# FFN weight prefetch on the SP queue re-paced with a new load semaphore, and Vector-engine prologue set-up moved after the first normalisation

A Trainium2 kernel in raw Bass, reviewed for correctness before it was run.

## The reference

~~~python
import numpy as np
import jax
import jax.numpy as jnp
def _softmax(x, axis=-1):
    return jax.nn.softmax(x, axis=axis)
def _gelu(x):
    return jax.nn.gelu(x, approximate=True)
def _silu(x):
    return jax.nn.silu(x)
def _sigmoid(x):
    return jax.nn.sigmoid(x)
def _layernorm(x, axis=-1, eps=1e-05):
    m = jnp.mean(x, axis=axis, keepdims=True)
    v = jnp.var(x, axis=axis, keepdims=True)
    return (x - m) / jnp.sqrt(v + eps)
def _scatter_add(tgt, idx, src, axis=0):
    return tgt.at[idx].add(src)
def _segment_sum(src, seg, n):
    return jax.ops.segment_sum(src, seg, n)
kernel_name = 'mk_xattn_ffn_d1_seqx_r4_383a61'
def setup_inputs(seed: int=0):
    np.random.seed(seed)
    _w = jnp.asarray
    def _rec_inputs():
        import jax
        import jax.numpy as jnp
        _rk = jax.random.key(seed)
        x = -0.0005146 + 1 * jax.random.normal(jax.random.fold_in(_rk, 1), (1, 2048, 256), jnp.float32)
        _lenS = 2048 - jax.random.randint(jax.random.fold_in(_rk, 7), (1,), 0, max(1, 2048 // 4) + 1, jnp.int32)
        _lenS2 = 1601 - jax.random.randint(jax.random.fold_in(_rk, 8), (1,), 0, max(1, 1601 // 4) + 1, jnp.int32)
        _ctx_768P = jax.random.normal(jax.random.fold_in(_rk, 11), (1, 16, 192), jnp.float32)
        _ctx_768c = jax.random.dirichlet(jax.random.fold_in(_rk, 511), 0.3 * jnp.ones((16,), jnp.float32), (1, 1601))
        _ctx_768t = jnp.einsum('bsk,bkd->bsd', _ctx_768c, _ctx_768P)
        _ctx_768t = _ctx_768t * jax.lax.rsqrt(jnp.mean(jnp.square(_ctx_768t)) + 1e-12) * 0.953939
        ctx_768 = -0.00040386 + 0.999972 * (_ctx_768t + 0.3 * jax.random.normal(jax.random.fold_in(_rk, 611), (1, 1601, 192), jnp.float32))
        _validS = jnp.arange(2048)[None, :] < _lenS[:, None]
        _validS2 = jnp.arange(1601)[None, :] < _lenS2[:, None]
        _causal = jnp.tril(jnp.ones((2048, 2048), dtype=bool))
        mask_BxS2_bk0 = jnp.logical_not(jnp.broadcast_to(_validS2[:, :], (1, 1601)))
        return (x, ctx_768, mask_BxS2_bk0)
    x, ctx_768, mask_BxS2_bk0 = _rec_inputs()
    def _L0_xattn_setup():
        import jax, jax.numpy as jnp
        import numpy as np
        DIM_IN, DIM_LAT, DIM_HEAD = (192, 256, 64)
        INNER = max(DIM_LAT, DIM_IN)
        HEADS = INNER // DIM_HEAD
        SCALE = DIM_HEAD ** (-0.5)
        RMS_EPS = 1e-08
        LN_EPS = 1e-05
        def layernorm(x, g, b):
            mu = jnp.mean(x, axis=-1, keepdims=True)
            var = jnp.mean((x - mu) ** 2, axis=-1, keepdims=True)
            return (x - mu) * jax.lax.rsqrt(var + LN_EPS) * g + b
        def rmsnorm(x, gamma):
            norm = jnp.sqrt(jnp.sum(x * x, axis=-1, keepdims=True)) * x.shape[-1] ** (-0.5)
            return x / jnp.maximum(norm, RMS_EPS) * gamma
        key = jax.random.key(seed)
        ks = jax.random.split(key, 12)
        b, n, m = (4, 1024, 128)
        x = jax.random.normal(ks[0], (b, n, DIM_IN), jnp.float32)
        latents = jax.random.normal(ks[1], (b, m, DIM_LAT), jnp.float32)
        mask = jax.random.randint(ks[2], (b, n), 0, 2).astype(bool)
        s = lambda k, sh, fan: jax.random.normal(k, sh, jnp.float32) * fan ** (-0.5)
        return {'x': x, 'latents': latents, 'mask': mask, 'ln_x_g': jnp.ones((DIM_IN,), jnp.float32), 'ln_x_b': jnp.zeros((DIM_IN,), jnp.float32), 'ln_l_g': jnp.ones((DIM_LAT,), jnp.float32), 'ln_l_b': jnp.zeros((DIM_LAT,), jnp.float32), 'qn_g': jnp.ones((DIM_HEAD,), jnp.float32), 'kn_g': jnp.ones((DIM_HEAD,), jnp.float32), 'Wq': s(ks[3], (INNER, DIM_LAT), DIM_LAT), 'Wkv': s(ks[4], (2 * INNER, DIM_IN), DIM_IN), 'Wlkv': s(ks[5], (2 * INNER, DIM_LAT), DIM_LAT), 'Wo': s(ks[6], (DIM_LAT, INNER), INNER), 'bo': jnp.zeros((DIM_LAT,), jnp.float32)}
    _L0_xattn_all = _L0_xattn_setup()
    _L0_xattn_in = {k: v for k, v in _L0_xattn_all.items() if k in ('ln_x_g', 'ln_x_b', 'ln_l_g', 'ln_l_b', 'qn_g', 'kn_g', 'Wq', 'Wkv', 'Wlkv', 'Wo', 'bo')}
    del _L0_xattn_all
    def _L0_ffn_setup():
        import jax, jax.numpy as jnp
        import numpy as np
        E, H, I, K = (8, 256, 512, 2)
        B, S = (4, 512)
        key = jax.random.key(seed)
        k1, k2, k3, k4 = jax.random.split(key, 4)
        x = jax.random.normal(k1, (B, S, H), dtype=jnp.float32)
        router_w = jax.random.uniform(k2, (E, H), dtype=jnp.float32, minval=-1.0, maxval=1.0) / np.sqrt(H).astype(np.float32)
        w13 = jax.random.normal(k3, (E, H, 2 * I), dtype=jnp.float32) * 0.02
        w2 = jax.random.normal(k4, (E, I, H), dtype=jnp.float32) * 0.02
        return {'x': x, 'router_w': router_w, 'w13': w13, 'w2': w2}
    _L0_ffn_all = _L0_ffn_setup()
    _L0_ffn_in = {k: v for k, v in _L0_ffn_all.items() if k in ('router_w', 'w13', 'w2')}
    del _L0_ffn_all
    return {'x': x, 'ctx_768': ctx_768, 'mask_BxS2_bk0': mask_BxS2_bk0, 'L0_xattn_ln_x_g': _L0_xattn_in['ln_x_g'], 'L0_xattn_ln_x_b': _L0_xattn_in['ln_x_b'], 'L0_xattn_ln_l_g': _L0_xattn_in['ln_l_g'], 'L0_xattn_ln_l_b': _L0_xattn_in['ln_l_b'], 'L0_xattn_qn_g': _L0_xattn_in['qn_g'], 'L0_xattn_kn_g': _L0_xattn_in['kn_g'], 'L0_xattn_Wq': _L0_xattn_in['Wq'], 'L0_xattn_Wkv': _L0_xattn_in['Wkv'], 'L0_xattn_Wlkv': _L0_xattn_in['Wlkv'], 'L0_xattn_Wo': _L0_xattn_in['Wo'], 'L0_xattn_bo': _L0_xattn_in['bo'], 'L0_ffn_router_w': _L0_ffn_in['router_w'], 'L0_ffn_w13': _L0_ffn_in['w13'], 'L0_ffn_w2': _L0_ffn_in['w2']}
def reference(x, ctx_768, mask_BxS2_bk0, L0_xattn_ln_x_g, L0_xattn_ln_x_b, L0_xattn_ln_l_g, L0_xattn_ln_l_b, L0_xattn_qn_g, L0_xattn_kn_g, L0_xattn_Wq, L0_xattn_Wkv, L0_xattn_Wlkv, L0_xattn_Wo, L0_xattn_bo, L0_ffn_router_w, L0_ffn_w13, L0_ffn_w2):
    import jax
    import jax.numpy as jnp
    def _L0_xattn_ref(x, latents, mask, ln_x_g, ln_x_b, ln_l_g, ln_l_b, qn_g, kn_g, Wq, Wkv, Wlkv, Wo, bo):
        import jax, jax.numpy as jnp
        import numpy as np
        DIM_IN, DIM_LAT, DIM_HEAD = (192, 256, 64)
        INNER = max(DIM_LAT, DIM_IN)
        HEADS = INNER // DIM_HEAD
        SCALE = DIM_HEAD ** (-0.5)
        RMS_EPS = 1e-08
        LN_EPS = 1e-05
        def layernorm(x, g, b):
            mu = jnp.mean(x, axis=-1, keepdims=True)
            var = jnp.mean((x - mu) ** 2, axis=-1, keepdims=True)
            return (x - mu) * jax.lax.rsqrt(var + LN_EPS) * g + b
        def rmsnorm(x, gamma):
            norm = jnp.sqrt(jnp.sum(x * x, axis=-1, keepdims=True)) * x.shape[-1] ** (-0.5)
            return x / jnp.maximum(norm, RMS_EPS) * gamma
        b, n, _ = x.shape
        m = latents.shape[1]
        xn = layernorm(x, ln_x_g, ln_x_b)
        ln = layernorm(latents, ln_l_g, ln_l_b)
        q = ln @ Wq.T
        kv = jnp.concatenate([xn @ Wkv.T, ln @ Wlkv.T], axis=1)
        k, v = (kv[..., :INNER], kv[..., INNER:])
        split_heads = lambda t: t.reshape(t.shape[0], t.shape[1], HEADS, DIM_HEAD).transpose(0, 2, 1, 3)
        q, k, v = (split_heads(q), split_heads(k), split_heads(v))
        qn = rmsnorm(q, qn_g) * SCALE
        kn = rmsnorm(k, kn_g)
        attn = jnp.einsum('bhid,bhjd->bhij', qn, kn)
        full_mask = jnp.pad(mask, ((0, 0), (0, m)), constant_values=True)
        attn = jnp.where(full_mask[:, None, None, :], attn, -jnp.finfo(attn.dtype).max)
        attn = jax.nn.softmax(attn, axis=-1)
        out = jnp.einsum('bhij,bhjd->bhid', attn, v)
        out = out.transpose(0, 2, 1, 3).reshape(b, m, INNER)
        return out @ Wo.T + bo
    def _L0_ffn_ref(x, router_w, w13, w2):
        import jax, jax.numpy as jnp
        import numpy as np
        E, H, I, K = (8, 256, 512, 2)
        B, S = (4, 512)
        logits = jnp.einsum('bsh,eh->bse', x, router_w)
        probs = jax.nn.softmax(logits, axis=-1)
        weights, indices = jax.lax.top_k(probs, K)
        weights = weights / (weights.sum(axis=-1, keepdims=True) + 1e-06)
        h13 = jnp.einsum('bsh,ehi->bsei', x, w13)
        gate, up = jnp.split(h13, 2, axis=-1)
        h = jax.nn.silu(gate) * up
        y = jnp.einsum('bsei,eih->bseh', h, w2)
        y_sel = jnp.take_along_axis(y, indices[..., None], axis=2)
        return (y_sel * weights[..., None]).sum(axis=2)
    x = x + _L0_xattn_ref(ctx_768, _layernorm(x, axis=-1), mask_BxS2_bk0, L0_xattn_ln_x_g, L0_xattn_ln_x_b, L0_xattn_ln_l_g, L0_xattn_ln_l_b, L0_xattn_qn_g, L0_xattn_kn_g, L0_xattn_Wq, L0_xattn_Wkv, L0_xattn_Wlkv, L0_xattn_Wo, L0_xattn_bo)
    x = x + _L0_ffn_ref(_layernorm(x, axis=-1), L0_ffn_router_w, L0_ffn_w13, L0_ffn_w2)
    return x
_drawn_inputs = setup_inputs
def setup_inputs(seed=0):
    import zlib
    import numpy as np
    out = dict(_drawn_inputs(seed))
    spreads = {'L0_xattn_ln_x_g': (1.0, 0.6),
     'L0_xattn_ln_x_b': (0.0, 0.374),
     'L0_xattn_ln_l_g': (1.0, 0.536),
     'L0_xattn_ln_l_b': (0.0, 0.1),
     'L0_xattn_qn_g': (1.0, 0.6),
     'L0_xattn_kn_g': (1.0, 0.6),
     'L0_xattn_bo': (0.0, 0.1)}
    factors = {'L0_ffn_router_w': 3.806, 'L0_ffn_w13': 3.305, 'L0_ffn_w2': 3.298}
    for name, (base, spread) in spreads.items():
        noise = np.random.default_rng([zlib.crc32(name.encode()), seed]).standard_normal(out[name].shape)
        drawn = base * np.exp(spread * noise) if base else spread * noise
        out[name] = jnp.asarray(drawn.astype(out[name].dtype))
    for name, factor in factors.items():
        out[name] = (out[name] * factor).astype(out[name].dtype)
    return out
~~~

## The kernel before

This version passed the check below.

Parts that the change does not touch are left out, as marked.

~~~python
import concourse.bass as bass
from concourse import mybir
from contextlib import ExitStack
F32 = mybir.dt.float32
F32R = mybir.dt.float32r
I32 = mybir.dt.int32
U32 = mybir.dt.uint32
U8 = mybir.dt.uint8
ALU = mybir.AluOpType
ACT = mybir.ActivationFunctionType
AX = mybir.AxisListType.X
P = 128
TOK, DIM = 2048, 256
CTX, CIN = 1601, 192
H, D = 4, 64
E, I = 8, 512
NT = TOK // P
NC = -(-CTX // P)
NK = NC + NT
KEYS = NK * P
A = D + 2
QB = 4
NB = NT // QB
VW = 2 * D + 1
NP = (NK + 1) // 2
NG = -(-KEYS // 512)
PIECE = KEYS // NG
assert PIECE * NG == KEYS
NM = QB * NG
ROWS = 2 * TOK
BLK = P
NBLK = (ROWS - E) // BLK + E
EW = (DIM // P) * 2 * I + (I // P) * DIM
WC = 256
BIG = 1e30
SCALE = D ** -0.5
LN_EPS = 1e-5
RMS_EPS = 1e-8
class Step:
# ... lines 40 to 44 left out
    @property
    def half(self):
        return self.off // 2 if self.i is None else self.i + self.off // 2
    @property
    def par(self):
        return self.off % 2
    def back(self, k):
        return Step(self.i, self.off - k)
def run_steps(eng, lo, hi, body):
    if (hi - lo) % 2 or hi - lo < 4 or lo < 5:
        body(Step(None, lo))
# ... lines 56 to 61 left out
def build(nc, x, ctx_in, mask, ln_x_g, ln_x_b, ln_l_g, ln_l_b, qn_g, kn_g, w_lat, w_ctx, wo_t, bo,
          router_t, w13, w2, out):
    xln_d = nc.dram_tensor("xln_d", [TOK, DIM], F32, kind="Internal").ap()
    v_d = nc.dram_tensor("v_d", [H, P, NK, VW], F32, kind="Internal").ap()
    wsp_d = nc.dram_tensor("wsp_d", [4 * E, P, EW // 2], F32, kind="Internal").ap()
    stack = ExitStack()
    def sb(name, shape, dt=F32, at=stack):
        return at.enter_context(nc.sbuf_tensor(name, shape, dt))
    def bank(name, n=1, at=stack):
        return at.enter_context(nc.psum_tensor(name, [P, n, 512], F32))
    with stack:
        names = {}
        def sem(name):
            if name not in names:
                names[name] = stack.enter_context(nc.semaphore(name))
# ... lines 77 to 124 left out
        V = sb("V", [P, 2, NK, VW], F32R, at=t1)
# ... lines 126 to 128 left out
        PT = sb("PT", [P, 3, 2, QB * P], at=part)
# ... lines 130 to 162 left out
        U = sb("U", [P, P], at=t2)
# ... lines 164 to 170 left out
        M = sb("M", [P, NT, E], at=t2)
# ... lines 172 to 181 left out
        G = sb("G", [P, 2 * NT, NBLK + 1], at=t2)
# ... lines 183 to 190 left out
        W = sb("W", [P, E, 2, EW], F32R)
# ... lines 192 to 215 left out
        M_BANKS = [bM[:, i, :] for i in range(2)]
        FIRST_BANKS = M_BANKS + [bS[i][:, k, :] for i in range(2) for k in range(2)]
# ... lines 218 to 222 left out
        def _(sp):
# ... lines 224 to 226 left out
            sp.wait_ge(sem("ctx_pad"), 1)
            sp.dma_start(ctxt[0:CTX - (NC - 1) * P, NC - 1, :], ctx_in[(NC - 1) * P:CTX, :])\
                .then_inc(sem("ctx_in_l"), 16)
            sp.dma_start(xall[:], x.rearrange("(t p) d -> p t d", p=P)).then_inc(sem("x_in"), 16)
            sp.dma_start(wl[:], w_lat.rearrange("(k p) n -> p k n", p=P)).then_inc(sem("wl_in"), 16)
            def v_store(s):
                sp.wait_ge(sem("v_lo"), s.v + 1)
                sp.dma_start(v_d[:, :, s.v, :].rearrange("h p c -> p h c"), Vs[:, s.par, :, :].bitcast(F32))\
                    .then_inc(sem(f"v_st{s.par}"), 16)
            run_steps(sp, 0, NK, v_store)
            def v_load(h):
                sp.dma_start(V[:, h % 2, :, :].bitcast(F32), v_d[h]).then_inc(sem(f"v_in{h % 2}"), 16)
# ... lines 239 to 245 left out
            NCH = EW // WC
# ... lines 247 to 260 left out
            for j in range(2):
                sp.sem_inc(sem(f"wst{j}"), 32)
            def store(e, i, ch):
                sp.wait_ge(sem("wsplit"), NCH * i + ch + 1)
                for part, buf in enumerate((whi[:, ch % 2, :].bitcast(F32), wraw[:, ch % 2, :])):
                    half, c = divmod(ch, NCH // 2)
                    sp.dma_start(wsp_d[4 * e + 2 * part + half, :, c * WC:(c + 1) * WC], buf).then_inc(sem(f"wst{ch % 2}"), 16)
                sp.wait_ge(sem(f"wst{ch % 2}"), 32 * (NCH // 2 * i + ch // 2) + 64)
            def expert_split(e, last):
# ... lines 270 to 273 left out
            EH = E // H
            for h in range(H):
                if h < H - 1:
                    with sp.Fori(0, EH) as i:
                        expert_split(EH * h + i, False)
                else:
                    for e in range(EH * h, E):
                        expert_split(e, e == E - 1)
                if h + 2 < H:
                    sp.wait_ge(sem("pv"), 3 + NP * NB * (h + 1))
                    v_load(h + 2)
            sp.wait_ge(sem("o_ev"), UNITS + 1)
            sp.dma_start(bob[:], bo.partition_broadcast(P)).then_inc(sem("c_bo"), 16)
            sp.dma_start(wot[:], wo_t.rearrange("(k p) n -> p k n", p=P)).then_inc(sem("c_wo"), 16)
            sp.dma_start(rt[:], router_t.rearrange("(k p) n -> p k n", p=P)).then_inc(sem("c_rt"), 16)
            xt = x.rearrange("(t p) d -> t p d", p=P)
            ot = out[0:TOK, :].rearrange("(t p) d -> t p d", p=P)
            xlt = xln_d.rearrange("(t p) d -> t p d", p=P)
            def load_x(s):
                sp.dma_start(xin[:, s.par, :], xt[s.v, :, :]).then_inc(sem(f"xin{s.par}"), 16)
            def io(s, more):
                sp.wait_ge(sem("x2"), s.v + 1)
                sp.dma_start(ot[s.v, :, :], x2[:, s.par, :]).then_inc(sem(f"ox{s.par}"), 16)
                if more:
                    load_x(s.back(-2))
                sp.wait_ge(sem("x3"), s.v + 1)
                sp.dma_start(xlt[s.v, :, :], x3[:, s.par, :]).then_inc(sem(f"ol{s.par}"), 16)
            Wq = W[:].rearrange("p e t (h c) -> p (e t h) c", h=2)
            def load_w(s):
                if not (s.i is None and s.off < 1):
                    b = s.back(1)
                    sp.wait_ge(sem(f"we{b.par}"), 16 * b.half + 16)
                    sp.sem_inc(sem("w_in"), 1)
                sp.dma_start(Wq[:, s.v, :].bitcast(F32), wsp_d[s.v, :, :]).then_inc(sem(f"we{s.par}"), 16)
            def tile_io(s, more):
                io(s, more)
                load_w(s)
            load_x(Step(None, 0))
            load_x(Step(None, 1))
            run_steps(sp, 0, NT - 2, lambda s: tile_io(s, True))
            for t in (NT - 2, NT - 1):
                tile_io(Step(None, t), False)
            sp.wait_ge(sem("zrow"), 1)
            sp.dma_start(out[TOK:TOK + BLK, :], zrow[:]).then_inc(sem("pad_out"), 16)
            for j in range(2):
                sp.wait_ge(sem(f"ox{j}"), NT // 2 * 16)
                sp.wait_ge(sem(f"ol{j}"), NT // 2 * 16)
            sp.wait_ge(sem("pad_out"), 16)
            sp.sem_inc(sem("rows_out"), 1)
            for t in range(NT, NT + 4):
                load_w(Step(None, t))
            sp.wait_ge(sem("routed"), 1)
            run_steps(sp, NT + 4, 4 * E, load_w)
            sp.wait_ge(sem(f"we{(4 * E - 1) % 2}"), 2 * E * 16)
            sp.sem_inc(sem("w_in"), 1)
        @block.gpsimd
        def _(pool):
            def held():
                pool.sem_inc(sem("pool_held"), 1)
            pool.memset(ident[:], 0.0).then_inc(sem("id0"), 1)
            pool.memset(ctxt[:, NC - 1, :], 0.0).then_inc(sem("ctx_pad"), 1)
            pool.memset(mcol[:], 0.0).then_inc(sem("mc0"), 1)
            pool.wait_ge(sem("id0"), 1)
            pool.affine_select(out=ident[:], in_=ident[:], compare_op=ALU.not_equal, fill=1.0, base=0,
                               pattern=[[-1, P]], channel_multiplier=1).then_inc(sem("ident"), 1)
            pool.memset(knat[:, :, :, D:D + 1], -1.0).then_inc(sem("kn0"), 1)
            pool.memset(Vs[:, :, :, D:D + 1].bitcast(F32), 1.0).then_inc(sem("v1"), 1)
            pool.memset(qnat[:, :, D:D + 1], 0.0).then_inc(sem("qn0"), 1)
            pool.memset(qnat[:, :, D + 1:D + 2], 1.0).then_inc(sem("qn0"), 1)
            pool.wait_ge(sem("ident"), 1)
            pool.wait_ge(sem("ctx_pad"), 1)
            pool.wait_ge(sem("mc0"), 1)
            pool.wait_ge(sem("kn0"), 1)
            pool.wait_ge(sem("v1"), 1)
            pool.wait_ge(sem("qn0"), 2)
            pool.memset(S2[D:P, :, :].bitcast(F32), 0.0).then_inc(sem("s20"), 1)
            pool.wait_ge(sem("s20"), 1)
            def pro(s, mk, qs):
                if mk:
                    t = s.back(1)
                    if not (t.i is None and t.off < 2):
                        pool.wait_ge(sem("kT_mm"), t.v - 1)
                    pool.wait_ge(sem("mcol"), 1)
                    held()
                    pool.tensor_copy(knat[:, t.par, :, D + 1], mcol[:, bass.ds(t.v, 1)].to_broadcast([P, H]))\
                        .then_inc(sem("kmask"), 1)
                if qs:
                    t = s.back(1 + NC)
                    pool.wait_ge(sem("q_n"), t.v + 1)
                    pool.tensor_tensor(q_by_head[:, :, t.v, 0:D], q_by_head[:, :, t.v, 0:D],
                                       gs[:].unsqueeze(1).to_broadcast([P, H, D]), ALU.mult)\
                        .then_inc(sem("q_s"), 1)
            for lo, hi, a in ((1, NC + 1, (1, 0)), (NC + 1, NK + 1, (1, 1))):
                run_steps(pool, lo, hi, lambda s, a=a: pro(s, *a))
            NCH = EW // WC
            def split(i, ch):
                n = NCH * i + ch
                half = NCH // 2 * i + ch // 2
                pool.wait_ge(sem(f"raw{ch % 2}"), 16 * half + 16)
                pool.wait_ge(sem(f"wst{ch % 2}"), 32 * half + 32)
                held()
                pool.tensor_copy(whi[:, ch % 2, :], wraw[:, ch % 2, :]).then_inc(sem("whi"), 1)
# ... lines 376 to 378 left out
            NG_ = len(POOL_PAIRS)
            SHARE = NCH * E // UNITS
# ... lines 381 to 394 left out
            def gather_heads(s):
# ... lines 396 to 398 left out
                pool.tensor_copy(heads(ost[:, s.par, :]), q_by_head[:, :, s.v, 0:D]).then_inc(sem("ost"), 1)
            run_steps(pool, 0, 4, gather_heads)
            pool.memset(zrow[:], 0.0).then_inc(sem("zrow"), 1)
            pool.iota(iot_i[:], pattern=[[1, P]], base=0, channel_multiplier=0).then_inc(sem("iota"), 1)
# ... lines 403 to 407 left out
            pool.affine_select(out=U[:], in_=U[:], compare_op=ALU.is_gt, fill=0.0, base=0,
                               pattern=[[1, P]], channel_multiplier=-1).then_inc(sem("U"), 1)
            run_steps(pool, 4, NT, gather_heads)
            pool.wait_ge(sem("routed"), 1)
            pool.wait_ge(sem("rows_out"), 1)
            def gather(s):
                if not (s.i is None and s.off < 2):
                    pool.wait_ge(sem("xTe_mm"), s.v - 1)
                    pool.wait_ge(sem(f"g_in{s.par}"), 16 * s.half)
                held()
                pool.tensor_copy(ring_g[:, s.par:s.par + 1], gidx[:, bass.ds(s.v, 1)]).then_inc(sem("rg"), 1)
# ... lines 419 to 423 left out
            def scatter(s):
                pool.wait_ge(sem("ysb"), s.v + 1)
                if not (s.i is None and s.off < 2):
                    pool.wait_ge(sem(f"add{s.par}"), 16 * s.half)
                held()
                pool.tensor_copy(ring_s[:, s.par:s.par + 1], sidx[:, bass.ds(s.v, 1)]).then_inc(sem("rs"), 1)
                pool.wait_ge(sem("rs"), s.v + 1)
                if not (s.i is None and s.off < 1):
                    b = s.back(1)
                    pool.wait_ge(sem(f"add{b.par}"), 16 * b.half + 16)
                held()
                pool.indirect_dma_start(out, bass.IndirectOffsetOnAxis(ap=ring_s[:, s.par:s.par + 1], axis=0),
# ... lines 436 to 442 left out
            for lo, hi, a in ((0, 3, (1, 0)), (3, NBLK, (1, 1)), (NBLK, NBLK + 3, (0, 1))):
                run_steps(pool, lo, hi, lambda s, a=a: step(s, *a))
            for j in range(2):
                pool.wait_ge(sem(f"add{j}"), 16 * ((NBLK + 1 - j) // 2))
        @block.scalar
        def _(act):
# ... lines 449 to 451 left out
            for n, (g, w) in enumerate(gains):
                for k in range(2):
                    r = min(P, w - k * P)
                    act.dma_start(cols[0:r, 2 * n + k:2 * n + k + 1],
                                  g[k * P:k * P + r].rearrange("(p a) -> p a", a=1)).then_inc(sem("cols"), 16)
            act.dma_start(gq[:, 0, :], qn_g.partition_broadcast(P)).then_inc(sem("gq"), 16)
            act.dma_start(gq[:, 1, :], kn_g.partition_broadcast(P)).then_inc(sem("gq"), 16)
            act.dma_start(m_u8[:, 0:NC - 1], mask[0:(NC - 1) * P].rearrange("(t p) -> p t", p=P),
                          allow_slow_non_contiguous=True).then_inc(sem("m_in"), 16)
            act.dma_start(m_u8[0:CTX - (NC - 1) * P, NC - 1:NC],
                          mask[(NC - 1) * P:CTX].rearrange("(p a) -> p a", a=1)).then_inc(sem("m_in"), 16)
            act.wait_ge(sem("bn"), NC)
            act.activation(sda[:, 0:NC], mvs[:, 0:NC, 1], ACT.Sqrt, bias=eps[:, 0:1]).then_inc(sem("sd_c"), 1)
            def pro(s, b, c):
# ... lines 466 to 478 left out
                if b:
                    act.wait_ge(sem("v_mm"), t.v + 1)
                    if not (t.i is None and t.off < 2):
                        act.wait_ge(sem(f"v_st{t.par}"), 16 * t.half)
                    act.copy(Vs[:, t.par, :, 0:D], heads(bV[t.par][:, 0, 0:DIM])).then_inc(sem("v_hi"), 1)
                    lo = 0 if b == 'l' else H
# ... lines 485 to 497 left out
            act.wait_ge(sem("s20"), 1)
            run_steps(act, 2, 4, lambda s: pro(s, 'c', 0))
            run_steps(act, 4, LAT_AT + 2, lambda s: pro(s, 'c', 1))
            lat_sd()
            for lo, hi, a in ((LAT_AT + 2, NC + 2, ('c', 1)), (NC + 2, NK + 2, ('l', 1)), (NK + 2, NK + 4, (0, 1))):
                run_steps(act, lo, hi, lambda s, a=a: pro(s, *a))
            act.sem_inc(sem("exp"), 2)
            act.wait_ge(sem("klo"), NK)
            act.wait_ge(sem("q_s"), NT)
# ... lines 507 to 562 left out
            for lo, hi, a in ((0, 2, (1, 0, 0)), (2, 4, (1, 1, 0)), (4, NT, (1, 1, 1)), (NT, NT + 2, (0, 1, 1)),
                              (NT + 2, NT + 4, (0, 0, 1))):
                run_steps(act, lo, hi, lambda s, a=a: fin(s, *a))
            act.wait_ge(sem("r_sh"), 1)
            act.activation(ra[:], rb[:], ACT.Exp).then_inc(sem("r_ex"), 1)
# ... lines 568 to 572 left out
                        act.wait_ge(sem("y_e"), t.v)
                    act.copy(hTe[:, 0, :, :], bH[:, 0, :].rearrange("p (k c) -> p k c", k=I // P))\
                        .then_inc(sem("hhi"), 1)
                if g:
                    t = s.back(1)
                    act.wait_ge(sem("g_mm"), t.v + 1)
                    if not (t.i is None and t.off < 1):
                        act.wait_ge(sem("hT_mm"), t.v)
                    act.activation(hs[:], bG[t.par][:, 0, :], ACT.Silu).then_inc(sem("silu"), 1)
                if x_:
                    act.wait_ge(sem("xTe_mm"), s.v + 1)
                    if not (s.i is None and s.off < 2):
                        act.wait_ge(sem("u_mm"), s.v - 1)
                    act.copy(xTe[:, s.par, 0, :, :], bXe[:, 0, 0:DIM].rearrange("p (k c) -> p k c", k=2))\
                        .then_inc(sem("xhi"), 1)
            for lo, hi, a in FFN_SEGMENTS:
                run_steps(act, lo, hi, lambda s, a=a: ffn(s, *a))
        @block.vector
        def _(dve):
            link_n = [0]
            def link(ins):
                link_n[0] += 1
                ins.then_inc(sem("link"), 1)
                dve.wait_ge(sem("link"), link_n[0])
            dve.memset(eps[:], LN_EPS).then_inc(sem("eps"), 1)
            dve.memset(xT[CIN - P:P, :, 1, :], 0.0).then_inc(sem("xT0"), 1)
            dve.memset(wc[CIN - P:P, 1, :], 0.0).then_inc(sem("wc0"), 1)
            dve.wait_ge(sem("m_in"), 32)
            dve.wait_ge(sem("mc0"), 1)
            NF = NC - 1
            link(dve.tensor_scalar(mcol[:, 0:NF], m_u8[:, 0:NF], -1.0, BIG, ALU.add, ALU.mult))
            link(dve.memset(mcol[:, NF:NC], -BIG))
            dve.tensor_scalar(mcol[0:CTX - NF * P, NF:NC], m_u8[0:CTX - NF * P, NF:NC], -1.0, BIG, ALU.add, ALU.mult)\
                .then_inc(sem("mcol"), 1)
            dve.wait_ge(sem("gq"), 32)
            dve.scalar_tensor_tensor(gs[:], gq[:, 0, :], SCALE, gq[:, 1, :], ALU.mult, ALU.mult)\
                .then_inc(sem("gs"), 1)
            def stats(src, t):
                dve.bn_stats(st6[:, t, :], src).then_inc(sem("bn0"), 1)
            def aggregate(lo, hi):
                for t in range(lo, hi):
                    dve.wait_ge(sem("bn0"), t + 1)
                    dve.bn_aggr(mvs[:, t, :], st6[:, t, :]).then_inc(sem("bn"), 1)
            for n, (lo, hi) in enumerate(CTX_LOADS):
                dve.wait_ge(sem(f"ctx_in{n}"), 16)
                for t in range(lo, hi):
                    stats(ctxt[:, t, :], t)
            dve.wait_ge(sem("ctx_in_l"), 16)
            stats(ctxt[:, NC - 1, :], NC - 1)
            aggregate(0, NC)
            dve.wait_ge(sem("sd_c"), 1)
            link(dve.reciprocal(rsd[:, 0:NC], sda[:, 0:NC]))
            def apply(t, kind):
                src = ctxt[:, t.v, :] if kind == 'c' else xall[:, t.back(NC).v, :]
                w = CIN if kind == 'c' else DIM
                if not (t.i is None and t.off < 2):
                    dve.wait_ge(sem("xT_mm"), t.v - 1)
                dve.tensor_scalar(xn[:, t.par, 0:w], src, mvs[:, t.v, 0:1], rsd[:, bass.ds(t.v, 1)],
                                  ALU.subtract, ALU.mult).then_inc(sem("ln"), 1)
            def pro(s, a, ln, b, c):
                if a:
                    dve.wait_ge(sem("xT_mm"), s.v + 1)
                    if not (s.i is None and s.off < 2):
                        dve.wait_ge(sem("v_mm"), s.v - 1)
                    for k in range(2):
                        r = P if (k == 0 or a == 'l') else CIN - P
                        g0 = 0 if a == 'c' else 4
                        dve.tensor_scalar(xT[0:r, s.par, k, :], bX[s.par][0:r, 0, k * P:(k + 1) * P],
                                          cols[0:r, g0 + k:g0 + k + 1], cols[0:r, g0 + 2 + k:g0 + 3 + k],
                                          ALU.mult, ALU.add).then_inc(sem("xT"), 1)
                if ln:
                    apply(s.back(-1), ln)
                if b:
                    t = s.back(2)
# ... lines 647 to 649 left out
                        .then_inc(sem("ss"), 1)
                if c:
                    c_ = s.back(4)
                    dve.wait_ge(sem("s2"), c_.v + 1)
                    dve.tensor_tensor(S1[D:2 * D, :, bass.ds(c_.v * P, P)],
                                      bK[0:D, 0, :].rearrange("p (h c) -> p h c", h=H),
                                      S2[0:D, :, bass.ds(c_.v * P, P)].bitcast(F32), ALU.subtract)\
                        .then_inc(sem("klo"), 1)
                if b:
                    dve.wait_ge(sem("v_hi"), t.v + 1)
                    dve.tensor_tensor(Vs[:, t.par, :, D + 1:VW], heads(bV[t.par][:, 0, 0:DIM]),
                                      Vs[:, t.par, :, 0:D].bitcast(F32), ALU.subtract).then_inc(sem("v_lo"), 1)
                    dve.wait_ge(sem("nrm"), t.v + 1)
                    dve.tensor_scalar(rn0[:, lo:2 * H], nrm[:, lo:2 * H], RMS_EPS, None, ALU.max)\
                        .then_inc(sem("rn0"), 1)
                    dve.wait_ge(sem("rn0"), t.v + 1)
                    dve.reciprocal(rn[:, lo:2 * H], rn0[:, lo:2 * H]).then_inc(sem("rn"), 1)
                    dve.wait_ge(sem("rn"), t.v + 1)
                    if b == 'l':
                        dve.tensor_tensor(q_by_head[:, :, t.back(NC).v, 0:D], heads(bA[t.par][:, 0, 0:DIM]),
                                          rn[:, 0:H].unsqueeze(2).to_broadcast([P, H, D]), ALU.mult)\
                            .then_inc(sem("q_n"), 1)
                    if not (t.i is None and t.off < 2):
                        dve.wait_ge(sem("kT_mm"), t.v - 1)
                    dve.tensor_tensor(knat[:, t.par, :, 0:D], heads(bA[t.par][:, 0, DIM:2 * DIM]),
                                      rn[:, H:2 * H].unsqueeze(2).to_broadcast([P, H, D]), ALU.mult)\
                        .then_inc(sem("knat"), 1)
            dve.wait_ge(sem("cols"), 128)
            apply(Step(None, 0), 'c')
            dve.wait_ge(sem("xT0"), 1)
            dve.wait_ge(sem("v1"), 1)
            run_steps(dve, 0, 2, lambda s: pro(s, 'c', 'c', 0, 0))
            run_steps(dve, 2, 4, lambda s: pro(s, 'c', 'c', 'c', 0))
            run_steps(dve, 4, LAT_AT + 1, lambda s: pro(s, 'c', 'c', 'c', 1))
            dve.wait_ge(sem("x_in"), 16)
            for t in range(NT):
                stats(xall[:, t, :], NC + t)
            aggregate(NC, NK)
            run_steps(dve, LAT_AT + 1, LAT_AT + 2, lambda s: pro(s, 'c', 'c', 'c', 1))
            L = slice(NC, NK)
            dve.wait_ge(sem("sd_l"), 1)
            link(dve.reciprocal(rsd[:, L], sda[:, L]))
            link(dve.tensor_tensor(va[:, L], rsd[:, L], rsd[:, L], ALU.mult))
            dve.tensor_tensor(va[:, L], va[:, L], mvs[:, L, 1], ALU.mult).then_inc(sem("v2"), 1)
            dve.wait_ge(sem("sd_l"), 2)
            link(dve.reciprocal(va[:, L], sda[:, L]))
            link(dve.tensor_tensor(rsd[:, L], rsd[:, L], va[:, L], ALU.mult))
            for lo, hi, a in ((LAT_AT + 2, NC - 1, ('c', 'c', 'c', 1)), (NC - 1, NC, ('c', 'l', 'c', 1)),
                              (NC, NC + 2, ('l', 'l', 'c', 1)), (NC + 2, NK - 1, ('l', 'l', 'l', 1)),
                              (NK - 1, NK, ('l', 0, 'l', 1)), (NK, NK + 2, (0, 0, 'l', 1)),
                              (NK + 2, NK + 4, (0, 0, 0, 1))):
                run_steps(dve, lo, hi, lambda s, a=a: pro(s, *a))
            dve.wait_ge(sem("q_s"), NT)
            dve.wait_ge(sem("s1"), NK)
            dve.wait_ge(sem("nrm"), NK)
            for j in range(2):
# ... lines 706 to 731 left out
            def o_out(v):
# ... lines 733 to 736 left out
                dve.tensor_tensor(qnat[:, bass.ds(v * QB, QB), 0:D], o[:, :, 0:D],
                                  orec[:].unsqueeze(2).to_broadcast([P, QB, D]), ALU.mult).then_inc(sem("o_ev"), 1)
            def p_lo(u, p):
                w = 2 if 2 * p + 1 < NK else 1
# ... lines 741 to 775 left out
            def fin(s, b, c, d):
                if b:
                    t = s.back(2)
                    dve.wait_ge(sem(f"xin{t.par}"), 16 * t.half + 16)
                    if not (t.i is None and t.off < 2):
                        dve.wait_ge(sem(f"ox{t.par}"), 16 * t.half)
                        dve.wait_ge(sem("x3"), t.v - 1)
                    dve.tensor_tensor(x2[:, t.par, :], xin[:, t.par, :], bob[:], ALU.add).then_inc(sem("xb"), 1)
# ... lines 784 to 787 left out
                if c:
# ... lines 789 to 795 left out
                    if not (q.i is None and q.off < 2):
                        dve.wait_ge(sem(f"ol{q.par}"), 16 * q.half)
                        dve.wait_ge(sem("x3T_mm"), q.v - 1)
                    dve.tensor_scalar(x3[:, q.par, :], x2[:, q.par, :], mv2[:, q.par, 0:1], rs2[:, 0:1],
                                      ALU.subtract, ALU.mult).then_inc(sem("x3"), 1)
                if b:
                    dve.wait_ge(sem("x2"), t.v + 1)
# ... lines 803 to 805 left out
                    dve.wait_ge(sem("st2"), t.v + 1)
                    dve.sem_inc(sem("dve_held"), 1)
                    dve.bn_aggr(mv2[:, t.par, :], st2[:]).then_inc(sem("mv2"), 1)
                if d:
# ... lines 810 to 812 left out
            for lo, hi, a in ((2, 3, (1, 0, 0)), (3, 5, (1, 1, 0))):
                run_steps(dve, lo, hi, lambda s, a=a: fin(s, *a))
            dve.wait_ge(sem("iota"), 3)
            link(dve.tensor_copy(iot[:], iot_i[:]))
            link(dve.tensor_copy(tid[:], tid_i[:]))
            link(dve.tensor_copy(pc[:], pc_i[:]))
            link(dve.tensor_scalar(thr[:], iot[:, 0:NBLK + 1], float(P), None, ALU.mult))
            link(dve.tensor_scalar(w8[:], iot[:, 0:E], -1.0, float(E), ALU.mult, ALU.add))
            for lo, hi, a in ((5, NT + 2, (1, 1, 1)),
                              (NT + 2, NT + 3, (0, 1, 1)), (NT + 3, NT + 5, (0, 0, 1))):
                run_steps(dve, lo, hi, lambda s, a=a: fin(s, *a))
            def over_e(ap):
                return ap.unsqueeze(2).to_broadcast([P, NT, E])
# ... lines 826 to 829 left out
            link(dve.tensor_reduce(sm[:], ra[:], AX, ALU.add))
            link(dve.reciprocal(sm[:], sm[:]))
            link(dve.tensor_tensor(pr[:], ra[:], over_e(sm[:]), ALU.mult))
            w8b = w8[:].unsqueeze(1).to_broadcast([P, NT, E])
            for k in range(2):
                link(dve.tensor_reduce(top_p[:, k, :], pr[:], AX, ALU.max))
                link(dve.tensor_tensor(ra[:], pr[:], over_e(top_p[:, k, :]), ALU.is_equal))
                link(dve.tensor_tensor(ra[:], ra[:], w8b, ALU.mult))
                link(dve.tensor_reduce(sm[:], ra[:], AX, ALU.max))
                link(dve.tensor_tensor(oh[:, k, :, :], w8b, over_e(sm[:]), ALU.is_equal))
                if k == 0:
                    link(dve.scalar_tensor_tensor(pr[:], oh[:, 0, :, :], -2.0, pr[:], ALU.mult, ALU.add))
            dve.tensor_tensor(M[:], oh[:, 0, :, :], oh[:, 1, :, :], ALU.add).then_inc(sem("M"), 1)
            link(dve.tensor_tensor(sm[:], top_p[:, 0, :], top_p[:, 1, :], ALU.add))
            link(dve.tensor_scalar(sm[:], sm[:], 1e-6, None, ALU.add))
            link(dve.reciprocal(sm[:], sm[:]))
            link(dve.tensor_tensor(wgt[:], top_p[:], sm[:].unsqueeze(1).to_broadcast([P, 2, NT]), ALU.mult))
            dve.wait_ge(sem("tot_mm"), 1)
            link(dve.tensor_copy(tot[:], bR[:, 0, P:2 * P].rearrange("p (t e) -> p t e", e=E)))
            link(dve.tensor_copy(ra[:], tot[:]))
            a_, b_ = ra, rb
            k = 1
            while k < NT:
                link(dve.tensor_copy(b_[:, 0:k, :], a_[:, 0:k, :]))
                link(dve.tensor_tensor(b_[:, k:NT, :], a_[:, k:NT, :], a_[:, 0:NT - k, :], ALU.add))
                a_, b_ = b_, a_
                k *= 2
            cnt = nb
            link(dve.tensor_copy(cs[:, 0, :], a_[:, NT - 1, :]))
            link(dve.tensor_tensor(cmp8[:], cs[:, 0, :].unsqueeze(2).to_broadcast([P, E, NT]),
                                   thr[:, 0:NT].unsqueeze(1).to_broadcast([P, E, NT]), ALU.is_gt))
            link(dve.tensor_reduce(nb[:], cmp8[:], AX, ALU.add))
            link(dve.tensor_copy(cs[:, 0, :], nb[:]))
            c = 0
            k = 1
            while k < E:
                link(dve.tensor_copy(cs[:, 1 - c, 0:k], cs[:, c, 0:k]))
                link(dve.tensor_tensor(cs[:, 1 - c, k:E], cs[:, c, k:E], cs[:, c, 0:E - k], ALU.add))
                c = 1 - c
                k *= 2
            link(dve.tensor_tensor(st128[:], cs[:, c, :], nb[:], ALU.subtract))
            link(dve.tensor_scalar(st128[:], st128[:], float(P), None, ALU.mult))
            link(dve.tensor_tensor(a_[:], a_[:], tot[:], ALU.subtract))
            link(dve.tensor_tensor(a_[:], a_[:], st128[:].unsqueeze(1).to_broadcast([P, NT, E]), ALU.add))
            link(dve.tensor_tensor(a_[:], a_[:], bR[:, 0, 0:P].rearrange("p (t e) -> p t e", e=E), ALU.add))
            for k in range(2):
                link(dve.tensor_tensor(b_[:], oh[:, k, :, :], a_[:], ALU.mult))
                link(dve.tensor_reduce(pos[:, k, :], b_[:], AX, ALU.add))
            flat = pos[:].rearrange("p k t -> p (k t)")
            R = 2 * NT
            link(dve.tensor_tensor(G[:], flat.unsqueeze(2).to_broadcast([P, R, NBLK + 1]),
                                   thr[:].unsqueeze(1).to_broadcast([P, R, NBLK + 1]), ALU.is_ge))
            link(dve.tensor_reduce(rr[:].rearrange("p k t -> p (k t)"), G[:], AX, ALU.add))
            link(dve.scalar_tensor_tensor(rr[:], rr[:], -float(P), pos[:], ALU.mult, ALU.add))
            link(dve.tensor_scalar(rr[:], rr[:], float(P), None, ALU.add))
            link(dve.tensor_tensor(mov[:, :, 1, :], G[:, :, 0:NBLK], G[:, :, 1:NBLK + 1], ALU.subtract))
            for k in range(2):
                link(dve.tensor_tensor(mov[:, k * NT:(k + 1) * NT, 0, :], mov[:, k * NT:(k + 1) * NT, 1, :],
                                       tid[:].unsqueeze(2).to_broadcast([P, NT, NBLK]), ALU.mult))
            link(dve.tensor_tensor(mov[:, :, 1, :], mov[:, :, 1, :],
                                   wgt[:].rearrange("p k t -> p (k t)").unsqueeze(2).to_broadcast([P, R, NBLK]),
                                   ALU.mult))
            rrf = rr[:].rearrange("p k t -> p (k t)")
            for k in range(0, R, OHR):
# ... lines 894 to 900 left out
            w = NBLK - 1
            link(dve.scalar_tensor_tensor(zt[:, 0:w], ef[:, 1:NBLK], float(E), ef[:, 0:w], ALU.mult, ALU.add))
            w = NBLK - 2
            link(dve.scalar_tensor_tensor(zt[:, 0:w], ef[:, 2:NBLK], float(E * E), zt[:, 0:w], ALU.mult, ALU.add))
            link(dve.tensor_copy(eid[:], zt[:]))
            dve.wait_ge(sem("tab_mm"), 1)
            link(dve.tensor_copy(tok[:], bR[:, 0, 256:256 + NBLK]))
            link(dve.tensor_copy(wtab[:], bR[:, 0, 256 + NBLK:256 + 2 * NBLK]))
            link(dve.tensor_scalar(gidx[:], tok[:], -1.0, 0.0, ALU.add, ALU.max))
            link(dve.tensor_scalar(zt[:], tok[:], 0.0, pc[:, 0:1], ALU.is_equal, ALU.mult))
            dve.scalar_tensor_tensor(sidx[:], tok[:], -1.0, zt[:], ALU.add, ALU.add).then_inc(sem("routed"), 1)
            def ffn(s, x_, g, h):
# ... lines 913 to 917 left out
                if g:
                    t = s.back(1)
                    dve.wait_ge(sem("silu"), t.v + 1)
                    dve.wait_ge(sem("u_mm"), t.v + 1)
                    dve.tensor_tensor(hs[:], hs[:], bU[t.par][:, 0, :], ALU.mult).then_inc(sem("hs"), 1)
                if x_:
                    dve.wait_ge(sem("xhi"), s.v + 1)
# ... lines 925 to 927 left out
                if h:
                    t = s.back(2)
                    dve.wait_ge(sem("y_e"), t.v + 1)
                    if not (t.i is None and t.off < 2):
                        dve.wait_ge(sem(f"add{t.par}"), 16 * t.half)
                    dve.tensor_scalar(ysb[:, t.par, :], bY[:, 0, 0:DIM], wtab[:, bass.ds(t.v, 1)], None, ALU.mult)\
                        .then_inc(sem("ysb"), 1)
            for lo, hi, a in FFN_SEGMENTS:
                run_steps(dve, lo, hi, lambda s, a=a: ffn(s, *a))
        @block.tensor
        def _(pe):
# ... lines 939 to 973 left out
            pe.wait_ge(sem("kn0"), 1)
            run_steps(pe, 0, 1, lambda s: pro(s, 0, 'c', 0))
            pe.wait_ge(sem("wc_in"), 16)
            pe.wait_ge(sem("wc_in2"), 16)
# ... lines 978 to 1147 left out
            def ffn(s, x_, g, h, eg, eh):
# ... lines 1149 to 1156 left out
                if g:
                    t = s.back(1)
                    pe.wait_ge(sem("w_in"), 4 * eg + 4)
                    pe.wait_ge(sem("xlo"), t.v + 1)
                    if not (t.i is None and t.off < 2):
# ... lines 1162 to 1170 left out
                if x_:
                    pe.wait_ge(sem(f"g_in{s.par}"), 16 * s.half + 16)
                    if not (s.i is None and s.off < 1):
                        pe.wait_ge(sem("xlo"), s.v)
# ... lines 1175 to 1199 left out
UNITS = H * NB
CTX_LOADS = ((0, 2), (2, NC - 1))
OHR = 4
LAT_AT = 6
SLOTS = [(p, c) for p in range(3, NP - 1) for c in ((0, 2) if p % 2 else (1,))][:NM // 2]
POOL_PAIRS = (2, 6, 8, 12)
DVE_PAIRS = tuple(p for p in range(NP) if p not in POOL_PAIRS)
assert len(SLOTS) == NM // 2
FFN_SEGMENTS = ((0, 1, (1, 0, 0)), (1, 2, (1, 1, 0)), (2, NBLK, (1, 1, 1)), (NBLK, NBLK + 1, (0, 1, 1)),
                (NBLK + 1, NBLK + 2, (0, 0, 1)))
def kernel(**inputs):
# ... lines 1211 to 1223 left out
    for name in arrays:
        arrays[name] = np.ascontiguousarray(arrays[name])
        args[name] = nc.dram_tensor(name, arrays[name].shape, mybir.dt.from_np(arrays[name].dtype),
                                    kind="ExternalInput").ap()
    args["out"] = nc.dram_tensor("out", [TOK + BLK, DIM], F32, kind="ExternalOutput").ap()
# ... lines 1229 to 1232 left out
~~~

## The change

The sync queue now loads one weight quarter per two token tiles while activations stream, so fewer weight bytes compete with the tile traffic. The remaining quarters go out after the rows are stored, two in flight, one per parity semaphore. The counter `w_in` still tells the tensor engine how many quarters have landed in order, and quarters from 20 on still wait for routing. On the Vector engine the mask column and gain product are computed after the first context tile is normalised, so the tensor engine can start sooner.

~~~diff
--- before.py
+++ after.py
@@ -298,17 +298,21 @@
                     load_x(s.back(-2))
                 sp.wait_ge(sem("x3"), s.v + 1)
                 sp.dma_start(xlt[s.v, :, :], x3[:, s.par, :]).then_inc(sem(f"ol{s.par}"), 16)
             Wq = W[:].rearrange("p e t (h c) -> p (e t h) c", h=2)
+            WF = NT // 2
+            def tile_io(s, more):
+                io(s, more)
+                if s.par == 0:
+                    if not (s.i is None and s.off < 2):
+                        sp.wait_ge(sem("we"), 16 * s.half)
+                        sp.sem_inc(sem("w_in"), 1)
+                    sp.dma_start(Wq[:, s.half, :].bitcast(F32), wsp_d[s.half, :, :]).then_inc(sem("we"), 16)
             def load_w(s):
-                if not (s.i is None and s.off < 1):
-                    b = s.back(1)
-                    sp.wait_ge(sem(f"we{b.par}"), 16 * b.half + 16)
+                if not (s.i is None and s.off < WF + 2):
+                    sp.wait_ge(sem(f"we{s.par}"), 16 * (s.half - WF // 2))
                     sp.sem_inc(sem("w_in"), 1)
                 sp.dma_start(Wq[:, s.v, :].bitcast(F32), wsp_d[s.v, :, :]).then_inc(sem(f"we{s.par}"), 16)
-            def tile_io(s, more):
-                io(s, more)
-                load_w(s)
             load_x(Step(None, 0))
             load_x(Step(None, 1))
             run_steps(sp, 0, NT - 2, lambda s: tile_io(s, True))
             for t in (NT - 2, NT - 1):
@@ -319,14 +323,16 @@
                 sp.wait_ge(sem(f"ox{j}"), NT // 2 * 16)
                 sp.wait_ge(sem(f"ol{j}"), NT // 2 * 16)
             sp.wait_ge(sem("pad_out"), 16)
             sp.sem_inc(sem("rows_out"), 1)
-            for t in range(NT, NT + 4):
-                load_w(Step(None, t))
+            sp.wait_ge(sem("we"), 16 * WF)
+            sp.sem_inc(sem("w_in"), 1)
+            run_steps(sp, WF, 5 * 4, load_w)
             sp.wait_ge(sem("routed"), 1)
-            run_steps(sp, NT + 4, 4 * E, load_w)
-            sp.wait_ge(sem(f"we{(4 * E - 1) % 2}"), 2 * E * 16)
-            sp.sem_inc(sem("w_in"), 1)
+            run_steps(sp, 5 * 4, 4 * E, load_w)
+            for j in range(2):
+                sp.wait_ge(sem(f"we{j}"), 16 * (4 * E - WF) // 2)
+                sp.sem_inc(sem("w_in"), 1)
         @block.gpsimd
         def _(pool):
             def held():
                 pool.sem_inc(sem("pool_held"), 1)
@@ -596,18 +602,8 @@
                 dve.wait_ge(sem("link"), link_n[0])
             dve.memset(eps[:], LN_EPS).then_inc(sem("eps"), 1)
             dve.memset(xT[CIN - P:P, :, 1, :], 0.0).then_inc(sem("xT0"), 1)
             dve.memset(wc[CIN - P:P, 1, :], 0.0).then_inc(sem("wc0"), 1)
-            dve.wait_ge(sem("m_in"), 32)
-            dve.wait_ge(sem("mc0"), 1)
-            NF = NC - 1
-            link(dve.tensor_scalar(mcol[:, 0:NF], m_u8[:, 0:NF], -1.0, BIG, ALU.add, ALU.mult))
-            link(dve.memset(mcol[:, NF:NC], -BIG))
-            dve.tensor_scalar(mcol[0:CTX - NF * P, NF:NC], m_u8[0:CTX - NF * P, NF:NC], -1.0, BIG, ALU.add, ALU.mult)\
-                .then_inc(sem("mcol"), 1)
-            dve.wait_ge(sem("gq"), 32)
-            dve.scalar_tensor_tensor(gs[:], gq[:, 0, :], SCALE, gq[:, 1, :], ALU.mult, ALU.mult)\
-                .then_inc(sem("gs"), 1)
             def stats(src, t):
                 dve.bn_stats(st6[:, t, :], src).then_inc(sem("bn0"), 1)
             def aggregate(lo, hi):
                 for t in range(lo, hi):
@@ -673,10 +669,20 @@
                         dve.wait_ge(sem("kT_mm"), t.v - 1)
                     dve.tensor_tensor(knat[:, t.par, :, 0:D], heads(bA[t.par][:, 0, DIM:2 * DIM]),
                                       rn[:, H:2 * H].unsqueeze(2).to_broadcast([P, H, D]), ALU.mult)\
                         .then_inc(sem("knat"), 1)
+            apply(Step(None, 0), 'c')
+            dve.wait_ge(sem("m_in"), 32)
+            dve.wait_ge(sem("mc0"), 1)
+            NF = NC - 1
+            link(dve.tensor_scalar(mcol[:, 0:NF], m_u8[:, 0:NF], -1.0, BIG, ALU.add, ALU.mult))
+            link(dve.memset(mcol[:, NF:NC], -BIG))
+            dve.tensor_scalar(mcol[0:CTX - NF * P, NF:NC], m_u8[0:CTX - NF * P, NF:NC], -1.0, BIG, ALU.add, ALU.mult)\
+                .then_inc(sem("mcol"), 1)
+            dve.wait_ge(sem("gq"), 32)
+            dve.scalar_tensor_tensor(gs[:], gq[:, 0, :], SCALE, gq[:, 1, :], ALU.mult, ALU.mult)\
+                .then_inc(sem("gs"), 1)
             dve.wait_ge(sem("cols"), 128)
-            apply(Step(None, 0), 'c')
             dve.wait_ge(sem("xT0"), 1)
             dve.wait_ge(sem("v1"), 1)
             run_steps(dve, 0, 2, lambda s: pro(s, 'c', 'c', 0, 0))
             run_steps(dve, 2, 4, lambda s: pro(s, 'c', 'c', 'c', 0))
@@ -853,9 +859,8 @@
                 link(dve.tensor_copy(b_[:, 0:k, :], a_[:, 0:k, :]))
                 link(dve.tensor_tensor(b_[:, k:NT, :], a_[:, k:NT, :], a_[:, 0:NT - k, :], ALU.add))
                 a_, b_ = b_, a_
                 k *= 2
-            cnt = nb
             link(dve.tensor_copy(cs[:, 0, :], a_[:, NT - 1, :]))
             link(dve.tensor_tensor(cmp8[:], cs[:, 0, :].unsqueeze(2).to_broadcast([P, E, NT]),
                                    thr[:, 0:NT].unsqueeze(1).to_broadcast([P, E, NT]), ALU.is_gt))
             link(dve.tensor_reduce(nb[:], cmp8[:], AX, ALU.add))
~~~

## The check

The check is the build for the chip, then a run in the instruction-level simulator with its race detector on. The run must end, and the outputs must be finite and agree with the reference within bounds. The ways it can end:

A. it passes
B. a data race: two accesses to the same memory (SBUF, PSUM or DRAM) that nothing orders, a PSUM bank conflict among them
C. a semaphore race: a wait that different increments can meet, or an increment or clear that is not ordered with a wait and can change what the wait sees
D. deadlock or hang: instructions wait on each other for ever, whether the build finds the cycle, the simulator stops, or the run times out
E. NaN or inf turns up in an output or on the way
F. wrong values: finite, but they differ from the reference by more than the check allows
G. a read of memory that was never written or still holds another tile's data, or an access out of bounds
H. the build refuses the kernel: no space, an operand or instruction that the hardware rules do not allow, or a check of the builder such as low-precision accumulation
I. the chip stops the program with an error

## The review, before the run

**SP tile phase.** `tile_io` loads quarter `s.half` on even tiles, for quarters 0 to 7. Tile 2 waits `we` >= 16 and tile 14 waits 112, each followed by one `w_in` increment, which makes 7. `sp.wait_ge(sem("we"), 16 * WF)` waits 128 and makes 8. One DMA is in flight on `we` at a time, so `w_in` = n means quarters 0..n-1 have landed. Safe.

**SP `load_w` phase, the place that deserves the least trust.** The design keeps two loads in flight. Step s waits for quarter s-2 on its parity semaphore, then adds one to `w_in`. Steps 8 and 9 have no predecessor and must skip both actions. The guard is `if not (s.i is None and s.off < WF + 2)`, and it can skip only when `s.i is None`, meaning an unrolled step.

`run_steps` unrolls a step when `(hi - lo) % 2 or hi - lo < 4 or lo < 5`. The call `run_steps(sp, WF, 5 * 4, load_w)` has lo = 8 and hi = 20. The difference is 12, which is even and at least 4, and lo is at least 5. Nothing is peeled, and steps 8 and 9 are the first loop trip with `s.i` set. The hidden rest of `run_steps` can hardly change this, because `half` and `par` show that loop steps carry an `i`. The other `off < 1` and `off < 2` guards that test `s` itself work because steps below 5 are always unrolled.

Step 8 therefore waits `16 * (s.half - WF // 2)` = 0, passes at once and raises `w_in` to 9. Step 9 does the same and makes 10. Neither quarter has landed, and quarter 8 has not been issued at the first increment. Step 11 makes 12 after waiting only for quarters 8 and 9. The total is 8 + 12 + 12 + 2 = 34, where 4·E = 32 is meant.

**Reader.** The tensor engine does `pe.wait_ge(sem("w_in"), 4 * eg + 4)`.
- Experts 0 and 1 wait for 4 and 8, which is sound.
- Expert 2 waits for 12, which is reached while quarter 10 is only in flight and quarter 11 is not issued.
- Expert 7 waits for 32, reached at step 31 with only quarters up to 29 awaited.

For experts 2 to 7 the last two quarters are unordered with the matmuls. By the store index `4 * e + 2 * part + half` these are the low-order weight parts. `routed`, `rows_out`, `g_in` and `xlo` do not cover these loads: `rows_out` precedes them, and the routing chain never waits for them. This is a DMA write of `Wq` against a tensor-engine read.

In simulated time the loads probably finish long before these experts' blocks run, so values may come out right. A detector that orders by the increment meeting the wait reports the race. One that joins everything incremented so far could miss it.

**Parity semaphores.** One load is in flight on each of `we0` and `we1`, apart from the zero waits. Step 20 waits 96, which is six loads. The final wait is 16·24//2 = 192, which is twelve loads each. No wait is ambiguous and none is unreachable.

**Reuse of W's space.** Every quarter is issued no earlier than before. Quarters 20 and up still follow `routed`. Safe.

**Vector engine move.** `apply(Step(None, 0), 'c')` needs `mvs` and `rsd`, ordered by `sd_c` and the linked reciprocal. The mask column waits `m_in` and `mc0`, whose producers do not depend on it. GpSimd still waits `mcol`. `gs` stays ahead of every `q_n` in Vector order. `link_n` counts in emission order. No deadlock.

**Other.** `cnt = nb` has no reader in the shown text. Shapes, dtypes and numerics do not change. `s.half` as an index stays within 0 to 7.

Chances: A 22%, B 62%, C 6%, D 2%, E 1%, F 4%, G 1%, H 2%, I 0%.

Forecast: B.

## The result

The version failed with a data race.

~~~text
RaceCondition: Single-core race (core 0)
READ(W) without proper synchronization with prior op WRITE(W) that updates we0 to 32, but this READ only waited on we0 >= 16. The prior op is SDMA packets on HWDGE queue of SP (qSPDynamicHW) engines 0,1,2,3,4,5,6,7,8,9,10,11,12,13,14,15 (#388 on engine 0).
Prior Instruction I-1234 :  SP DMACopy out=[dt.float32@W_set:R[SP_tmp_1228][[49152, 128], [1, 1536]], R64[SP_bcreg0_lo:SP_bcreg0_hi]] in=[dt.float32@wsp_d_set:R[SP_tmp_1232][[1536, 128], [1, 1536]], R64[SP_bcreg0_lo:SP_bcreg0_hi]] queue=qSPDynamicHW mode=Copy oob_is_err=True cce_op=AluOpType.bypass single_packet=False ant_dge_precooked=True  update:S[we0]+=16
Current Instruction I-11454 :  PE Matmult out=[dt.float32@bG0_set:[[512, 128], [1, 512]]] in=[dt.float32r@W_set:R[PE_tmp_11452][[49152, 128], [1, 512]], dt.float32r@xTe_set:[[1024, 128], [1, 128]]] start_tensor_calc=False stop_tensor_calc=False tile_size=(128, 128) tile_position=(0, 0) 
~~~

## The repair

A later version passed the same check. Against the failing version:

~~~diff
--- before.py
+++ after.py
@@ -320,19 +320,21 @@
             sp.wait_ge(sem("zrow"), 1)
             sp.dma_start(out[TOK:TOK + BLK, :], zrow[:]).then_inc(sem("pad_out"), 16)
             for j in range(2):
                 sp.wait_ge(sem(f"ox{j}"), NT // 2 * 16)
                 sp.wait_ge(sem(f"ol{j}"), NT // 2 * 16)
             sp.wait_ge(sem("pad_out"), 16)
             sp.sem_inc(sem("rows_out"), 1)
             sp.wait_ge(sem("we"), 16 * WF)
             sp.sem_inc(sem("w_in"), 1)
-            run_steps(sp, WF, 5 * 4, load_w)
+            load_w(Step(None, WF))
+            load_w(Step(None, WF + 1))
+            run_steps(sp, WF + 2, 5 * 4, load_w)
             sp.wait_ge(sem("routed"), 1)
             run_steps(sp, 5 * 4, 4 * E, load_w)
             for j in range(2):
                 sp.wait_ge(sem(f"we{j}"), 16 * (4 * E - WF) // 2)
                 sp.sem_inc(sem("w_in"), 1)
         @block.gpsimd
         def _(pool):
             def held():
                 pool.sem_inc(sem("pool_held"), 1)
~~~

## Why

**The lines.** The fault is `run_steps(sp, WF, 5 * 4, load_w)` combined with the guard in `load_w`, `if not (s.i is None and s.off < WF + 2)`. Steps 8 and 9 have no earlier load on `we0` or `we1`, so they must skip both the wait and the increment of `w_in`. The guard can skip only a step whose `i` is None.

`run_steps` shows its peeling test: `(hi - lo) % 2 or hi - lo < 4 or lo < 5`. With lo = 8 and hi = 20 the difference is 12 and none of the three conditions holds. Steps 8 and 9 therefore run as the first loop trip, with `i` set, and the guard does not skip them.

**The arithmetic.** At step 8 the wait is `16 * (s.half - WF // 2)` = 16·(4 − 4) = 0. It passes at once, and `w_in` goes from 8 to 9. Step 9 does the same and makes 10. From there `w_in` runs two ahead of what SP has waited for:

- Step 10 waits `we0` >= 16, which is quarter 8, raises `w_in` to 11, then issues quarter 10. That is the second load on `we0` and brings it to 32.
- Step 11 waits `we1` >= 16, which is quarter 9, and raises `w_in` to 12.

The tensor engine's `pe.wait_ge(sem("w_in"), 4 * eg + 4)` asks for 12 when `eg` is 2, so it is met by step 11's increment. Behind that increment SP's highest wait on `we0` is for 16. This is the pair in the message: the write "updates we0 to 32", the read "only waited on we0 >= 16". Among the waits on 4·`eg` + 4, only `eg` = 2 gives this pair. For `eg` = 3, step 15 makes 16 after a wait of 48 on `we0`.

The sizes agree as well. The DMA writes rows of 1536, which is EW/2, one quarter, into `W` rows of 8·2·3072 = 49152.

The same count leaves the last two quarters of each of experts 2 to 7 unordered with the matmuls. The run stopped at the first report, so the others rest on arithmetic only.

**The repair.** `load_w(Step(None, WF))` and `load_w(Step(None, WF + 1))` give steps 8 and 9 an `i` of None with off 8 and 9, both below 10. They now issue their loads without waiting or counting. `run_steps(sp, WF + 2, 5 * 4, load_w)` starts at step 10, where the wait is real whether or not `i` is set.

Step s now leaves `w_in` at s − 1 with quarters 0 to s − 2 landed. The value 12 comes at step 13, after `we0` >= 32 at step 12 and `we1` >= 32 at step 13. Step 31 leaves 30, and the final loop over `j` makes 32 = 4·E. This restores the missing order, so it is a cure and does not merely silence the check.

The repair leaves everything else alone: `tile_io`, the `we` waits, the moved Vector-engine set-up and the removed `cnt = nb`. None of these is involved.

**Not settled.** The body of `run_steps` after its test is left out. That steps 8 and 9 carried `i` is inferred from the test and fits the message. Had they been skipped, `w_in` >= 12 would already imply `we0` >= 32. The run does not show whether the matmul read old bytes.

## On a chip

The missing order is real on a chip too: the overview page of the Trainium skill calls unsynchronised access by independent engines a real hazard, and a matmul that overtook the load would use old bytes in place of the weights and give wrong values with no error. Whether it ever overtakes depends on timing that no run shows; quarter 10 is issued before SP's wait on `routed`, which suggests a lead, but nothing shown measures it.

## The review in hindsight

The review was right, and for the reason the tool gives. The deciding step was putting lo = 8 and hi = 20 into the test of `run_steps` and concluding "Nothing is peeled, and steps 8 and 9 are the first loop trip with `s.i` set." It then carried the two early increments through to the reader: "Expert 2 waits for 12, which is reached while quarter 10 is only in flight". That is the write and the read in the message.

The total of 34 against 32 shows the same two early increments in another way; it rests on the same reading of `run_steps`.

One line was too broad: "Every quarter is issued no earlier than before." Before the change a quarter waited for its immediate predecessor. Now quarter 21, for example, waits only for quarter 19, so it may be issued while quarter 20 is still in flight. The conclusion about reuse still holds, because quarters 16 to 19 stay behind `rows_out` and the later ones behind `routed`, as they were.

## What to carry to other kernels

When a first-trip guard tests for an unrolled step, put the actual bounds of every call into the unrolling rule; a guard that works for a range starting at 0 can be dead for one starting at 8. A wait whose threshold works out to 0 is no wait, and an increment behind it can announce data that has not landed. Compare the counter's final total with the number of items it counts, here 34 against 32. Then take one reader's threshold and list which loads had been waited for when the counter reached it.
